# A change to a kernel

A Trainium2 kernel in raw Bass. Each change is traced through the code before it is run; then its result is given, and at the end why.

## The inputs

The reference program's inputs, by name, type and shape:

~~~text
x: float32 [3125, 128]
src: int32 [50000]
dst: int32 [50000]
edge_attr_64: float32 [50000, 64]
edge_type_6: int32 [50000]
L0_gnn_W1l: float32 [128, 128]
L0_gnn_b1: float32 [128]
L0_gnn_W1r: float32 [128, 128]
L0_gnn_W2l: float32 [128, 128]
L0_gnn_b2: float32 [128]
L0_gnn_W2r: float32 [128, 128]
L1_gnn_nw1: float32 [128, 128]
L1_gnn_nb1: float32 [128]
L1_gnn_nw2: float32 [128, 128]
L1_gnn_nb2: float32 [128]
L1_gnn_ew1: float32 [64, 128]
L1_gnn_eb1: float32 [128]
L1_gnn_ew2: float32 [128, 128]
L1_gnn_eb2: float32 [128]
L1_gnn_m0w1: float32 [384, 128]
L1_gnn_m0b1: float32 [128]
L1_gnn_m0w2: float32 [128, 128]
L1_gnn_m0b2: float32 [128]
L1_gnn_m1w1: float32 [384, 128]
L1_gnn_m1b1: float32 [128]
L1_gnn_m1w2: float32 [128, 128]
L1_gnn_m1b2: float32 [128]
L1_gnn_aw1: float32 [128, 128]
L1_gnn_ab1: float32 [128]
L1_gnn_aw2: float32 [128, 128]
L1_gnn_ab2: float32 [128]
L2_gnn_W_l: float32 [6, 128, 128]
L2_gnn_W_r: float32 [6, 128, 128]
L2_gnn_b: float32 [6, 128]
L2_gnn_emb: float32 [6, 128]
L2_gnn_gamma: float32 [128]
L2_gnn_beta: float32 [128]
L3_gnn_W: float32 [128, 128]
L3_gnn_b: float32 [128]
~~~

## The kernel

This version passes the check below. Parts that the changes do not touch are left out, as marked.

~~~python
from contextlib import ExitStack
import concourse.bass as bass
from concourse import mybir
from concourse.alu_op_type import AluOpType as ALU
F32 = mybir.dt.float32
I32 = mybir.dt.int32
ACT = mybir.ActivationFunctionType
AX_X = mybir.AxisListType.X
DVE_ENGINE = (mybir.EngineType.DVE,)
PE_ENGINE = (mybir.EngineType.PE,)
P = 128
N_NODES = 3125
N_EDGES = 50000
D = 128
D_EDGE = 64
TYPES = 6
# ... lines 17 to 23 stand in the diff
BODY = 16
HALF = BODY // 2
PAIRS = BODY // 2
ITERS = NCH // BODY
# ... lines 28 to 45 stand in the diff
        ("m0b2", D), ("m1b2", D), ("gamma", D), ("beta", D)]
def columns(parts):
    at, out = 0, {}
# ... lines 49 to 54 left out
SPREAD = ["m0b2", "m1b2", "gamma", "beta"]
def gnn_kernel(nc, src, dst, etype, x, ea, wpack, rows, out):
    ctx = ExitStack()
    with ctx:
        def sb(name, shape, dt=F32):
            return ctx.enter_context(nc.sbuf_tensor(name, shape, dt))
        def sem(name):
            return ctx.enter_context(nc.semaphore(name))
        rec_dram = nc.dram_tensor("records", (NS + EPAD - N_EDGES, REC), F32).ap()
        hb_dram = nc.dram_tensor("backward_messages", (2 * NS, HB), F32).ap()
        h1_dram = nc.dram_tensor("table_h1", (NPAD, D), F32).ap()
        uw_dram = [nc.dram_tensor(f"table_uw{m}", (NPAD, 2 * D), F32).ap() for m in range(2)]
# ... lines 67 to 73 stand in the diff
        spread = sb("bias_spread", [P, len(SPREAD), D])
        def W(name, lo=0, n=None):
            a, b = W_AT[name]
            return w_sb[:, a + lo:(a + lo + n if n else b)]
        def R(name):
            a, b = R_AT[name]
            return r_sb[0:1, a:b]
        iota128 = sb("iota128", [P, P])
        ident = sb("ident", [P, P])
        tri = sb("tri", [P, P])
        ones = sb("ones_sq", [P, P])
        iota_b = sb("iota_blocks", [P, NB])
# ... lines 86 to 92 stand in the diff
        l2_row = sb("l2_bias_row", [1, D])
        start = sb("first_chunks", [P, 2, NB])
        blkrow = sb("block_of_chunk", [1, 2, NCH], I32)
        dloc = sb("dst_local", [P, NCHX])
        sloc = sb("src_local", [P, NCHX])
        cw = sb("edge_weight", [P, NCHX])
        srcidx = sb("src_rows", [P, NCHX], I32)
        yidx = sb("y_rows", [P, NCHX], I32)
        posidx = sb("back_slots", [P, NCHX], I32)
        types1h = sb("types_onehot", [P, NCHX, TYPES])
# ... lines 103 to 108 stand in the diff
        small = sb("small", [P, 8, NB])
        ints = sb("small_ints", [P, 2, NB], I32)
        arena = sb("arena", [P, ARENA])
        top = [0]
        def take(n):
            top[0] += n
            assert top[0] <= ARENA
            return arena[:, top[0] - n:top[0]]
# ... lines 117 to 119 left out
        fld = take(4 * EC).rearrange("p (k e) -> p k e", k=4)
        tmp_f = take(3 * EC).rearrange("p (k e) -> p k e", k=3)
        rec_row = take(EC).bitcast(I32)
# ... lines 123 to 134 stand in the diff
        nA, nB, nC, nD = nodes
        gathered = take(PAIRS * 2 * 2 * D)
        gat_sb = gathered.rearrange("p (n k f) -> p n k f", n=PAIRS, k=2)
        nE = gathered[:, 0:NB * D].rearrange("p (b f) -> p b f", b=NB)
        table = take(NB * 2 * D)
# ... lines 140 to 158 stand in the diff
        consts = sem("consts")
# ... lines 160 to 178 stand in the diff
        y_out = [sem(f"y_out{h}") for h in range(8)]
# ... lines 180 to 191 left out
        S = {name: Stage(groups, taker) for name, groups, taker in [
            ("xT", GROUPS, "act"), ("aggT", GROUPS, "act"), ("h1", GROUPS, "act"), ("h1T", GROUPS, "act"),
            ("agg2T", GROUPS, "act"), ("o0", GROUPS, "dve"), ("x1T", GROUPS, "act"), ("nh", GROUPS, "act"),
            ("emb", GROUPS, "act"),
            ("uw0", TABLE_GROUPS, "act"), ("accT0", GROUPS, "act"), ("new0", GROUPS, "dve"),
            ("ah0", GROUPS, "act"), ("emb0", GROUPS, "act"),
# ... lines 198 to 212 left out
        class Linear:
            def __init__(self, name, number, rows_dram, index, counts=False, weighted=False, stored=0):
# ... lines 215 to 221 left out
                self.mm = sem(name + "_mm")
                self.added = sem(name + "_added")
        class Message:
            def __init__(self, m, stored):
# ... lines 226 to 229 left out
                self.loaded = [sem(f"m{m}_loaded{h}") for h in range(2)]
# ... lines 231 to 239 stand in the diff
                self.added = sem(f"m{m}_added")
# ... lines 241 to 246 stand in the diff
        pass_b = Linear("b", 1, h1_dram, srcidx, stored=16)
# ... lines 248 to 255 left out
        def _(sp):
# ... lines 257 to 259 left out
            sp.dma_start(w_sb[:, :], wpack).then_inc(w_in, 16)
            sp.dma_start(r_sb[:, :], rows).then_inc(w_in, 16)
            for k, name in enumerate(SPREAD):
# ... lines 263 to 295 stand in the diff
            for L in layers:
                sp.wait_ge(S[f"uw{L.m}"].out, S[f"uw{L.m}"].end)
# ... lines 298 to 312 stand in the diff
                    sp.dma_start(hb_in[:, q, :, :].rearrange("p c r -> p (c r)"),
                                 hb_by_lane[:, bass.ds(col, 4 * HB)]).then_inc(L.b_in[q], 16)
                for q in range(4):
                    load_quad(q, q * 4 * HB)
                with sp.Fori(0, LASTI) as i:
                    for q in range(4):
                        sp.wait_ge(L.b_mm, i * PAIRS + 2 * q + 2)
# ... lines 320 to 333 left out
        def _(pool):
# ... lines 335 to 347 left out
            pool.iota(pad_row, [[1, EC]], base=0, channel_multiplier=EC,
                      allow_small_or_imprecise_dtypes=True).then_inc(consts, 1)
# ... lines 350 to 373 stand in the diff
                        out=gat_sb[:, n, k, 0:wide], out_offset=None, in_=rows,
                        in_offset=bass.IndirectOffsetOnAxis(ap=gring[:, 2 * n + k:2 * n + k + 1], axis=0))\
# ... lines 376 to 431 left out
        def _(act):
            def evacuate(name, dst_t, func=ACT.Copy, bias=None):
                st = S[name]
                for g in range(GROUPS):
                    act.wait_ge(st.mm, st.mm0 + g + 1)
                    src_ps = banks[g % 4][:, 0:width(g)]
                    if bias is None:
# ... lines 439 to 444 stand in the diff
                act.wait_ge(norm_var, k + 1)
# ... lines 446 to 451 stand in the diff
            evacuate("h1T", nB)
# ... lines 453 to 457 left out
            for L in layers:
                m = L.m
                st = S[f"uw{m}"]
                for g in range(st.groups):
                    n = min(2, NB - 2 * g)
# ... lines 463 to 478 stand in the diff
                    act.wait_ge(L.sent[n], i * 32 + L.sent0)
# ... lines 480 to 492 stand in the diff
                    evacuate("emb0", nD, ACT.Identity, W("ab2"))
# ... lines 494 to 496 left out
            for b in range(NB):
                if b >= 8:
                    act.wait_ge(y_out[b % 8], 16 * (b // 8))
                for h, (lo, hi) in enumerate(((0, 4 * D), (4 * D, TYPES * D))):
                    act.wait_ge(st.mm, st.mm0 + 2 * b + h + 1)
# ... lines 502 to 510 left out
        def _(dve):
            links = [0]
            def link(ins):
                links[0] += 1
                ins.then_inc(chain, 1)
                dve.wait_ge(chain, links[0])
# ... lines 517 to 526 left out
            for key in range(2):
# ... lines 528 to 560 left out
                link(dve.scalar_tensor_tensor(out=tmp_f[:, 0, :], in0=tmp_f[:, 1, :], scalar=float(NCH),
                                              in1=tmp_f[:, 2, :], op0=ALU.mult, op1=ALU.add))
                if key == 0:
# ... lines 564 to 612 stand in the diff
            link(dve.tensor_copy(sloc[:, every], mc_i[:, 1, :]))
# ... lines 614 to 637 left out
            def linear(p):
                def hot(i, n):
                    for k in range(2):
                        col = i * BODY + (2 * n + k)
                        last = dve.tensor_scalar(onehot[:, n % 4, k, :], iota128[:, :], dloc[:, bass.ds(col, 1)],
                                                 cw[:, bass.ds(col, 1)] if p.weighted else None, ALU.is_equal,
                                                 *([ALU.mult] if p.weighted else []))
                    last.then_inc(p.onehot, 1)
# ... lines 646 to 664 left out
                dve.wait_ge(p.added, NCH)
            def message(L):
                def hot(i, n):
                    for k in range(2):
# ... lines 669 to 682 stand in the diff
                        dve.wait_ge(L.c6, i * BODY + 2 * n)
                        dve.tensor_tensor(c6, sum_ps[n % 2][:, 256:256 + 2 * TYPES].rearrange("p (k t) -> p k t", k=2),
                                          types1h[:, bass.ds(i * BODY + 2 * n, 2), :], ALU.mult).then_inc(L.c6, 1)
# ... lines 686 to 688 left out
                    if L.m == 0:
                        dve.wait_ge(L.c6, i * BODY + (2 * n + 1))
                        dve.tensor_reduce(cw[:, bass.ds(i * BODY + 2 * n, 2)], c6, AX_X, ALU.add).then_inc(L.c6, 1)
# ... lines 692 to 694 left out
                for h in range(2):
# ... lines 696 to 713 stand in the diff
                        dve.wait_ge(L.sent[k], i * 32 + (L.sent0 + 32))
                    list_half(pring, posidx, 0, i * BODY + BODY, L.pos_ready)
# ... lines 716 to 737 stand in the diff
                    add(i, PAIRS - 1, blks)
                dve.wait_ge(L.b_added, NCH)
            def norm(k, to):
# ... lines 741 to 745 left out
                dve.tensor_reduce(small[:, 1, :], nE, AX_X, ALU.add).then_inc(norm_var, 1)
# ... lines 747 to 794 left out
            dve.tensor_tensor(nC, acc[:, :, 0:D], nA, ALU.add).then_inc(ready["hT"], 1)
            dve.wait_ge(S["o3"].out, S["o3"].end)
            link(dve.tensor_tensor(nD, nD, nA, ALU.add))
            norm(4, nC).then_inc(out_done, 1)
# ... lines 799 to 814 stand in the diff
                if before >= 0:
                    last_stage = list(S.values())[before]
                    pe.wait_ge(last_stage.out, last_stage.end)
                for g in range(st.groups):
                    if g >= 4:
                        pe.wait_ge(st.out, st.out0 + g - 3)
                    emit(g, banks[g % 4]).then_inc(st.mm, 1)
# ... lines 822 to 843 left out
            def linear(p):
                with pe.Fori(0, ITERS) as i:
                    for n in range(PAIRS):
                        pe.wait_ge(p.onehot, i * PAIRS + (n + 1))
                        pe.wait_ge(p.added, i * BODY + 2 * max(n - 1, 0))
                        pe.wait_ge(p.gathered[n], i * 32 + (p.gathered0 + 32))
                        for k in range(2):
# ... lines 851 to 854 left out
                            last = pe.matmul(sum_ps[n % 2][:, k * 256:k * 256 + D], onehot[:, n % 4, k, :],
# ... lines 856 to 887 stand in the diff
                    pe.wait_ge(L.added, i * BODY + 2 * max(n - 1, 0))
                    for k in range(2):
                        if L.m == 0:
# ... lines 891 to 915 stand in the diff
                                             hb_in[:, n // 2, 2 * (n % 2) + k, :], start=True, stop=True)
                        last.then_inc(L.b_mm, 1)
# ... lines 918 to 984 left out
def kernel(**inputs):
# ... lines 986 to 989 left out
    def edge_list(v, fill):
        flat = np.full(EPAD, fill, v.dtype)
        flat[:N_EDGES] = v
# ... lines 993 to 999 stand in the diff
    for name in ("nw1", "nw2", "aw1", "aw2", "m0w2", "m1w2"):
# ... lines 1001 to 1006 left out
    for name, (lo, hi) in W_AT.items():
# ... lines 1008 to 1013 left out
    for name, (lo, hi) in R_AT.items():
# ... lines 1015 to 1017 left out
    ea = np.zeros((EPAD, D_EDGE), np.float32)
# ... lines 1019 to 1029 left out
~~~

## The check

Each version is built for the chip and then run in the instruction-level simulator with its race detector on. The run must end, and the outputs must be finite and agree with the reference within bounds. A version can fail by a data race, a semaphore race, a deadlock, NaN or inf, wrong values, a read of memory that it has not written, or a refusal by the build. The simulator fills memory that was never written with NaN and refuses most reads of bytes that still belong to an earlier tile.

## Change 1, to the kernel above

~~~diff
--- before.py
+++ after.py
@@ -17,7 +17,10 @@
 EPS = 1e-5
 NB = -(-N_NODES // P)
 NPAD = NB * P
-EC = -(-N_EDGES // P)
+SORT_GROUPS = 7
+SORT_BODY = 4 * SORT_GROUPS
+EC = -(-N_EDGES // P // SORT_BODY) * SORT_BODY
+SORT_ITERS = EC // SORT_BODY
 EPAD = EC * P
 NCH = -(-(N_EDGES + NB * (P - 1)) // P // 16) * 16
 NS = NCH * P
@@ -28,18 +31,16 @@
 LASTI = ITERS - 1
 NCHX = NCH + BODY
 FIELDS = 4
-REC = D_EDGE + FIELDS
+EW = 2 * D
+REC = EW + FIELDS
 HB = D + 2
 ACCW = D + TYPES
-PIECES = 8
-PIECE = -(-EC // PIECES)
-MCH = NCH // PIECES
 ARENA = 36800
 GROUPS = -(-NB // 4)
-assert NCH % BODY == 0 and NCH % PIECES == 0 and NCH // 4 <= P
+assert NCH % BODY == 0 and NCH // 4 <= P
 assert NCH * P >= N_EDGES + NB * (P - 1) - (P - 1)
 WEIGHTS = [("w1l", D), ("w1r", D), ("w2l", D), ("w2r", D), ("nw1", D), ("nw2", D), ("aw1", D), ("aw2", D),
-           ("ew1", D), ("ew2t", D), ("w3", D), ("m0w1", 3 * D), ("m0w2", D), ("m1w1", 3 * D), ("m1w2", D),
+           ("ewa", D), ("ewb", D), ("ew2t", D), ("w3", D), ("m0w1", 3 * D), ("m0w2", D), ("m1w1", 3 * D), ("m1w2", D),
            ("wl", TYPES * D), ("wr", TYPES * D), ("nb1", 1), ("nb2", 1), ("ab1", 1), ("ab2", 1), ("eb1", 1),
            ("eb2", 1)]
 ROWS = [("b1", D), ("b2", D), ("ab2", D), ("b3", D), ("m0b1", D), ("m1b1", D), ("lb", 2 * TYPES * D),
@@ -67,7 +68,7 @@
         y_dram = nc.dram_tensor("table_y", (NPAD * TYPES, D), F32).ap()
         x3_dram = nc.dram_tensor("table_x3", (NPAD, D), F32).ap()
         blk_dram = nc.dram_tensor("chunk_blocks", (2, NCH), I32).ap()
-        rec_by_lane = rec_dram[0:NS, :].rearrange("(p c) r -> p (c r)", p=P)
+        rec_by_lane = rec_dram[0:NS, :].rearrange("(p c) r -> p c r", p=P)
         hb_by_lane = hb_dram[0:NS, :].rearrange("(p c) r -> p (c r)", p=P)
         w_sb = sb("weights", [P, W_COLS])
         r_sb = sb("bias_rows", [1, R_COLS])
@@ -86,7 +87,7 @@
         iota_t = sb("iota_types", [P, TYPES])
         chunk_no = sb("chunk_no", [P, 4])
         eps_col = sb("eps_col", [P, 1])
-        we2 = sb("edge_to_hidden", [P, 2, 2, D])
+        we2 = sb("edge_to_hidden", [P, EW])
         wca = sb("node_to_table", [P, 2, 2, D])
         c_row = sb("hidden_bias_rows", [1, 2, D])
         wrs = sb("wr_sum", [P, D])
@@ -103,6 +104,7 @@
         invdeg = sb("inv_degree", [P, NB])
         indeg = sb("in_degree", [P, NB])
         icnt = sb("inv_type_count", [P, NB, TYPES])
+        srow = sb("sort_index_ring", [P, SORT_BODY], I32)
         gring = sb("gather_index_ring", [P, BODY], I32)
         pring = sb("scatter_index_ring", [P, BODY], I32)
         lane_row = sb("blank_slot_rows", [P, NCH])
@@ -123,12 +125,13 @@
         pad_row = take(EC)
         onehot_b = take(NB * (EC + 1)).rearrange("p (b e) -> p b e", b=NB)
         running = take(NB * (EC + 1)).rearrange("p (b e) -> p b e", b=NB)
-        staging = take(2 * PIECE * REC).rearrange("p (h e r) -> p h e r", h=2, r=REC)
-        rec_blank = arena[:, top[0]:top[0] + 26 * REC].rearrange("p (c r) -> p c r", r=REC)
-        take(26 * REC)
-        hb_blank = take(13 * HB).rearrange("p (c r) -> p c r", r=HB)
-        meta = onehot_b.rearrange("p b e -> p (b e)")[:, 0:2 * MCH * REC]\
-            .rearrange("p (h c r) -> p h c r", h=2, r=REC)
+        staging = take(SORT_BODY * REC).rearrange("p (e r) -> p e r", r=REC)
+        ea_sb = take(SORT_BODY * D_EDGE).rearrange("p (g f) -> p g f", g=SORT_GROUPS)
+        ea_t = take(2 * 2 * P).rearrange("p (n f) -> p n f", n=2)
+        hid_sb = take(2 * 4 * P).rearrange("p (n f) -> p n f", n=2)
+        rec_blank = take(REC)
+        hb_blank = take(HB)
+        meta = onehot_b.rearrange("p b e -> p (b e)")[:, 0:NCH * FIELDS].rearrange("p (c r) -> p c r", r=FIELDS)
         top[0] = 0
         acc = take(NB * ACCW).rearrange("p (b f) -> p b f", b=NB)
         nodes = [take(NB * D).rearrange("p (b f) -> p b f", b=NB) for _ in range(4)]
@@ -140,19 +143,17 @@
         lt = table.rearrange("p (b f) -> p b f", b=NB)
         y_ring = table[:, 0:8 * TYPES * D].rearrange("p (n f) -> p n f", n=8)
         onehot = take(4 * 2 * P).rearrange("p (n k f) -> p n k f", n=4, k=2)
-        ot_sb = take(2 * 2 * P).rearrange("p (n f) -> p n f", n=2)
-        eat_sb = take(2 * 2 * P).rearrange("p (n f) -> p n f", n=2)
-        hid_sb = take(2 * 2 * P).rearrange("p (n f) -> p n f", n=2)
+        ot_sb = take(4 * 2 * P).rearrange("p (n f) -> p n f", n=4)
         pre = take(2 * 2 * (2 * D + 2)).rearrange("p (n k f) -> p n k f", n=2, k=2)
         hf_sb = take(2 * 2 * D).rearrange("p (n k f) -> p n k f", n=2, k=2)
         hb_sb = take(PAIRS * 2 * HB).rearrange("p (n k f) -> p n k f", n=PAIRS, k=2)
-        rec_sb = take(2 * HALF * REC).rearrange("p (h c r) -> p h c r", h=2, r=REC)
+        e_sb = take(2 * HALF * D).rearrange("p (h c f) -> p h c f", h=2, f=D)
         hb_in = take(4 * 4 * HB).rearrange("p (q c r) -> p q c r", q=4, r=HB)
         c6 = take(2 * TYPES).rearrange("p (k t) -> p k t", k=2)
         def flat(node):
             return node.rearrange("p b f -> p (b f)")
         banks = [ctx.enter_context(nc.psum_tensor(f"bank{i}", [P, 512], F32)) for i in range(8)]
-        tr_ps, hid_ps, pre_ps, sum_ps = banks[0:2], banks[2:4], banks[4:6], banks[6:8]
+        tr_ps, pre_ps, sum_ps = banks[0:2], banks[2:6], banks[6:8]
         keys_in = sem("keys_in")
         x_in = sem("x_in")
         w_in = sem("w_in")
@@ -160,19 +161,26 @@
         const_links = sem("const_links")
         blanks = sem("blanks")
         blanks_out = sem("blanks_out")
+        hb_blanks_out = sem("hb_blanks_out")
         rank_tot = sem("rank_tot")
         rank_sum = sem("rank_sum")
         map_ready = sem("map_ready")
         map_out = sem("map_out")
         map_in = sem("map_in")
-        fields_in = [sem(f"fields_in{h}") for h in range(2)]
-        ea_in = [sem(f"ea_in{h}") for h in range(2)]
-        rec_out = [sem(f"rec_out{h}") for h in range(2)]
-        meta_in = [sem(f"meta_in{h}") for h in range(2)]
-        meta_used = sem("meta_used")
+        ranked = sem("ranked")
+        ea_in = [sem(f"ea_in{g}") for g in range(SORT_GROUPS)]
+        ea_turned = sem("ea_turned")
+        ea_turned_out = sem("ea_turned_out")
+        e_hid = sem("e_hid")
+        e_hid_out = sem("e_hid_out")
+        e_mm = sem("e_mm")
+        rec_ready = sem("rec_ready")
+        rec_out = [sem(f"rec_out{g}") for g in range(SORT_GROUPS)]
+        meta_in = sem("meta_in")
         lane_rows = sem("lane_rows")
         sort_done = sem("sort_done")
         fold_mm = sem("fold_mm")
+        folded = sem("folded")
         chain = sem("vector_chain")
         tables = sem("tables_stored")
         waits_passed = sem("waits_passed")
@@ -231,9 +239,8 @@
                 self.onehot = sem(f"m{m}_onehot")
                 self.turned = sem(f"m{m}_turned")
                 self.turned_out = sem(f"m{m}_turned_out")
-                self.hid = sem(f"m{m}_hid")
-                self.hid_out = sem(f"m{m}_hid_out")
                 self.pre = sem(f"m{m}_pre")
+                self.half = sem(f"m{m}_half_summed")
                 self.summed = sem(f"m{m}_summed")
                 self.relu = sem(f"m{m}_relu")
                 self.mm = sem(f"m{m}_mm")
@@ -241,6 +248,8 @@
                 self.c6 = sem(f"m{m}_c6")
                 self.b_in = [sem(f"b{m}_in{q}") for q in range(4)]
                 self.b_onehot = sem(f"b{m}_onehot")
+                self.b_squares = sem(f"b{m}_squares")
+                self.b_onehot_dve = sem(f"b{m}_onehot_by_vector")
                 self.b_mm = sem(f"b{m}_mm")
                 self.b_added = sem(f"b{m}_added")
         pass_a = Linear("a", 0, x, srcidx, counts=True)
@@ -263,33 +272,32 @@
                 a, b = R_AT[name]
                 sp.dma_start(spread[:, k, :], rows[0:1, a:b].to_broadcast([P, D])).then_inc(w_in, 16)
             sp.wait_ge(blanks, 3)
-            for k in range(NCH // 26):
-                sp.dma_start(rec_by_lane[:, k * 26 * REC:(k + 1) * 26 * REC],
-                             rec_blank.rearrange("p c r -> p (c r)")).then_inc(blanks_out, 16)
-            for s in range(PIECES):
-                h, lo, hi = s % 2, s * PIECE, min((s + 1) * PIECE, EC)
-                if s >= 2:
-                    sp.wait_ge(rec_out[h], 16 * PIECE * (s // 2))
-                sp.dma_start(staging[:, h, 0:hi - lo, 0:D_EDGE],
-                             ea.rearrange("(p e) f -> p e f", p=P)[:, lo:hi, :]).then_inc(ea_in[h], 16)
-            for k in range(NCH // 13):
-                sp.dma_start(hb_by_lane[:, k * 13 * HB:(k + 1) * 13 * HB],
-                             hb_blank.rearrange("p c r -> p (c r)")).then_inc(blanks_out, 16)
+            sp.dma_start(rec_by_lane, rec_blank.unsqueeze(1).to_broadcast([P, NCH, REC])).then_inc(blanks_out, 16)
+            def load_features(g, col):
+                sp.dma_start(ea_sb[:, g, :],
+                             ea.rearrange("(p e) f -> p (e f)", p=P)[:, bass.ds(col, 4 * D_EDGE)])\
+                    .then_inc(ea_in[g], 16)
+            for g in range(SORT_GROUPS):
+                load_features(g, g * 4 * D_EDGE)
+            sp.dma_start(hb_by_lane.rearrange("p (c r) -> p c r", r=HB),
+                         hb_blank.unsqueeze(1).to_broadcast([P, NCH, HB])).then_inc(hb_blanks_out, 16)
+            with sp.Fori(0, SORT_ITERS - 1) as i:
+                for g in range(SORT_GROUPS):
+                    sp.wait_ge(ea_turned, i * SORT_GROUPS + (g + 1))
+                    load_features(g, (i + 1) * (SORT_BODY * D_EDGE) + g * 4 * D_EDGE)
             sp.wait_ge(map_ready, 2)
             for k in range(2):
                 sp.dma_start(blk_dram[k].rearrange("(q c) -> q c", c=4),
                              ints[0:NCH // 4, k, 0:4]).then_inc(map_out, 16)
             sp.wait_ge(map_out, 32)
             sp.dma_start(blkrow[0:1, :, :], blk_dram.rearrange("(a k) c -> a k c", a=1)).then_inc(map_in, 16)
-            sp.wait_ge(rec_out[0], 16 * PIECE * (PIECES // 2))
-            sp.wait_ge(rec_out[1], 16 * (EC - PIECE * (PIECES // 2)))
-            for s in range(PIECES):
-                if s >= 2:
-                    sp.wait_ge(meta_used, s - 1)
-                sp.dma_start(meta[:, s % 2, :, :].rearrange("p c r -> p (c r)"),
-                             rec_by_lane[:, s * MCH * REC:(s + 1) * MCH * REC]).then_inc(meta_in[s % 2], 16)
+            for g in range(SORT_GROUPS):
+                sp.wait_ge(rec_out[g], 64 * SORT_ITERS)
+            for k in range(4):
+                part = slice(k * NCH // 4, (k + 1) * NCH // 4)
+                sp.dma_start(meta[:, part, :], rec_by_lane[:, part, EW:REC]).then_inc(meta_in, 16)
             sp.wait_ge(sort_done, 1)
-            sp.wait_ge(blanks_out, 16 * (NCH // 26 + NCH // 13))
+            sp.wait_ge(hb_blanks_out, 16)
             sp.dma_start(nA, x.rearrange("(b p) f -> p b f", p=P)).then_inc(x_in, 16)
             sp.wait_ge(S["h1"].out, S["h1"].end)
             sp.dma_start(h1_dram.rearrange("(b p) f -> p b f", p=P), nD).then_inc(tables, 16)
@@ -298,15 +306,15 @@
                 table_v = uw_dram[L.m].rearrange("(b p) f -> p b f", p=P)
                 sp.dma_start(table_v[:, :, 0:D], lt[:, :, D:2 * D]).then_inc(tables, 16)
                 sp.dma_start(table_v[:, :, D:2 * D], lt[:, :, 0:D]).then_inc(tables, 16)
-                def load_half(h, col):
-                    sp.dma_start(rec_sb[:, h, :, :].rearrange("p c r -> p (c r)"),
-                                 rec_by_lane[:, bass.ds(col, HALF * REC)]).then_inc(L.loaded[h], 16)
+                def load_half(h, chunk):
+                    sp.dma_start(e_sb[:, h, :, :], rec_by_lane[:, bass.ds(chunk, HALF), L.m * D:(L.m + 1) * D])\
+                        .then_inc(L.loaded[h], 16)
                 for h in range(2):
-                    load_half(h, h * HALF * REC)
+                    load_half(h, h * HALF)
                 with sp.Fori(0, LASTI) as i:
                     for h in range(2):
-                        sp.wait_ge(L.turned, i * PAIRS + 4 * h + 4)
-                        load_half(h, (i + 1) * (BODY * REC) + h * HALF * REC)
+                        sp.wait_ge(L.half, i * PAIRS + (4 * h + 4))
+                        load_half(h, (i + 1) * BODY + h * HALF)
                 for n in range(PAIRS):
                     sp.wait_ge(L.sent[n], L.sent0 + PER_PASS)
                 def load_quad(q, col):
@@ -350,24 +358,24 @@
             pool.iota(lane_row[:, :], [[1, NCH]], base=NS, channel_multiplier=NCH,
                       allow_small_or_imprecise_dtypes=True).then_inc(lane_rows, 1)
             pool.wait_ge(const_links, 4)
-            pool.memset(rec_blank[:, :, D_EDGE + 1:D_EDGE + 2], -1.0).then_inc(blanks, 1)
-            pool.memset(hb_blank[:, :, D:D + 1], -1.0).then_inc(blanks, 1)
+            pool.memset(rec_blank[:, EW + 1:EW + 2], -1.0).then_inc(blanks, 1)
+            pool.memset(hb_blank[:, D:D + 1], -1.0).then_inc(blanks, 1)
             pool.affine_select(out=ident[:, :], in_=ident[:, :], compare_op=ALU.not_equal, fill=1.0,
                                base=0, pattern=[[-1, P]], channel_multiplier=1).then_inc(consts, 1)
             pool.affine_select(out=tri[:, :], in_=ones[:, :], compare_op=ALU.is_ge, fill=0.0,
                                base=-1, pattern=[[1, P]], channel_multiplier=-1).then_inc(consts, 1)
             pool.memset(small[:, 7, :], 1.0).then_inc(blanks, 1)
-            pool.wait_ge(blanks_out, 16 * (NCH // 26))
-            for s in range(PIECES):
-                h, lo, hi = s % 2, s * PIECE, min((s + 1) * PIECE, EC)
-                pool.wait_ge(fields_in[h], s // 2 + 1)
-                pool.wait_ge(ea_in[h], 16 * (s // 2 + 1))
-                for e in range(lo, hi):
-                    pool.indirect_dma_start(
-                        out=rec_dram, out_offset=bass.IndirectOffsetOnAxis(ap=rec_row[:, e:e + 1], axis=0),
-                        in_=staging[:, h, e - lo, :], in_offset=None).then_inc(rec_out[h], 16)
             def passed():
                 pool.sem_inc(waits_passed, 1)
+            pool.wait_ge(blanks_out, 16)
+            with pool.Fori(0, SORT_ITERS) as i:
+                for g in range(SORT_GROUPS):
+                    pool.wait_ge(rec_ready, i * SORT_GROUPS + (g + 1))
+                    passed()
+                    for e in range(4 * g, 4 * g + 4):
+                        pool.indirect_dma_start(
+                            out=rec_dram, out_offset=bass.IndirectOffsetOnAxis(ap=srow[:, e:e + 1], axis=0),
+                            in_=staging[:, e, :], in_offset=None).then_inc(rec_out[g], 16)
             def gather(p, rows, n, wide):
                 for k in range(2):
                     pool.indirect_dma_start(
@@ -439,6 +447,31 @@
                         act.activation(span(dst_t, g), src_ps, func).then_inc(st.out, 1)
                     else:
                         act.activation(span(dst_t, g), src_ps, func, bias=bias).then_inc(st.out, 1)
+            def onehots_by_source(L):
+                mine = [n for n in range(PAIRS) if n % 4 != 3]
+                def squares(i, at):
+                    n = mine[at]
+                    act.wait_ge(L.b_onehot, i * len(mine) + max(at - 2, 0))
+                    act.wait_ge(L.b_in[n // 2], i * 16 + 16)
+                    for k in range(2):
+                        last = act.activation(ot_sb[:, n % 4, k * P:(k + 1) * P], iota128[:, :], ACT.Square,
+                                              scale=-1.0, bias=hb_in[:, n // 2, 2 * (n % 2) + k, D:D + 1])
+                    last.then_inc(L.b_squares, 1)
+                def relu_of(i, at):
+                    n = mine[at]
+                    act.wait_ge(L.b_squares, i * len(mine) + (at + 1))
+                    act.wait_ge(L.b_mm, i * PAIRS + max(n - 3, 0))
+                    act.activation(onehot[:, n % 4, :, :].rearrange("p k f -> p (k f)"), ot_sb[:, n % 4, :],
+                                   ACT.Relu, scale=-1.0, bias=ones[:, 0:1]).then_inc(L.b_onehot, 1)
+                act.wait_ge(L.mm, NCH // 2)
+                act.wait_ge(L.onehot, NCH // 2 + 2)
+                act.wait_ge(L.turned, NCH // 2 + 1)
+                with act.Fori(0, ITERS) as i:
+                    for at in range(len(mine)):
+                        squares(i, at)
+                        if at:
+                            relu_of(i, at - 1)
+                    relu_of(i, len(mine) - 1)
             def norm(k):
                 act.wait_ge(norm_centred, k + 1)
                 act.activation(flat(nE), flat(nD), ACT.Square).then_inc(norm_squared, 1)
@@ -446,6 +479,26 @@
                 act.activation(small[:, 2, :], small[:, 1, :], ACT.Sqrt, bias=eps_col[:, 0:1],
                                scale=1.0 / D).then_inc(norm_std, 1)
             act.wait_ge(consts, 8)
+            act.wait_ge(w_in, 16 * (2 + len(SPREAD)))
+            act.wait_ge(fold_mm, 1)
+            for m in range(2):
+                act.activation(wca[:, m, 0, :], W(f"m{m}w1", 2 * D, D), ACT.Copy)
+                act.activation(wca[:, m, 1, :], W(f"m{m}w1", 0, D), ACT.Copy)
+                act.activation(c_row[0:1, m, :], banks[1][0:1, 256 + m * D:256 + (m + 1) * D], ACT.Copy)
+            act.activation(we2[:, :], banks[1][:, 0:EW], ACT.Copy).then_inc(folded, 1)
+            def features_out(i, g):
+                act.wait_ge(ea_turned, i * SORT_GROUPS + (g + 1))
+                act.wait_ge(e_hid, i * SORT_GROUPS + max(g - 1, 0))
+                act.activation(ea_t[:, g % 2, :], banks[g % 2][:, 0:2 * P], ACT.Copy).then_inc(ea_turned_out, 1)
+            def hidden_out(i, g):
+                act.wait_ge(e_hid, i * SORT_GROUPS + (g + 1))
+                act.wait_ge(e_mm, i * SORT_GROUPS + max(g - 1, 0))
+                act.activation(hid_sb[:, g % 2, :], banks[2 + g % 2][:, :], ACT.Relu, bias=W("eb1"))\
+                    .then_inc(e_hid_out, 1)
+            with act.Fori(0, SORT_ITERS) as i:
+                for g in range(SORT_GROUPS):
+                    features_out(i, g)
+                    hidden_out(i, g)
             evacuate("xT", nB)
             evacuate("aggT", nC)
             evacuate("h1", nD, ACT.Relu)
@@ -463,16 +516,10 @@
                     act.wait_ge(st.mm, st.mm0 + g + 1)
                     act.activation(lt[:, 2 * g:2 * g + n, :].rearrange("p b f -> p (b f)"),
                                    banks[g % 4][:, 0:n * 2 * D], ACT.Copy).then_inc(st.out, 1)
-                def turned_out(i, n):
-                    act.wait_ge(L.turned, i * PAIRS + (n + 1))
-                    act.wait_ge(L.pre, i * PAIRS + max(n - 1, 0))
-                    act.activation(ot_sb[:, n % 2, :], tr_ps[n % 2][:, 0:2 * P], ACT.Copy)
-                    act.activation(eat_sb[0:D_EDGE, n % 2, :], tr_ps[n % 2][0:D_EDGE, 2 * P:4 * P], ACT.Copy)\
+                def turned_out(n, count):
+                    act.wait_ge(L.turned, count + 1)
+                    act.activation(ot_sb[:, n % 4, :], tr_ps[n % 2][:, 0:2 * P], ACT.Copy)\
                         .then_inc(L.turned_out, 1)
-                def hidden_out(i, n):
-                    act.wait_ge(L.hid, i * PAIRS + (n + 1))
-                    act.activation(hid_sb[:, n % 2, :], hid_ps[n % 2][:, 0:2 * P], ACT.Relu, bias=W("eb1"))\
-                        .then_inc(L.hid_out, 1)
                 def relu(i, n):
                     act.wait_ge(L.summed, i * PAIRS + (n + 1))
                     act.wait_ge(L.mm, i * PAIRS + max(n - 1, 0))
@@ -480,13 +527,15 @@
                     act.activation(hf_sb[:, n % 2, :, :], pre[:, n % 2, :, 0:D], ACT.Relu)
                     act.activation(hb_sb[:, n, :, :], pre[:, n % 2, :, D:2 * D + 2], ACT.Relu)\
                         .then_inc(L.relu, 1)
+                turned_out(0, 0)
                 with act.Fori(0, ITERS) as i:
                     for n in range(PAIRS):
-                        turned_out(i, n)
-                        hidden_out(i, n)
+                        act.wait_ge(L.mm, i * PAIRS + max(n - 2, 0))
+                        turned_out(n + 1, i * PAIRS + (n + 1))
                         if n:
                             relu(i, n - 1)
                     relu(i, PAIRS - 1)
+                onehots_by_source(L)
                 evacuate(f"accT{m}", nB)
                 evacuate(f"ah{m}", nB, ACT.Relu, W("ab1"))
                 if m == 0:
@@ -564,49 +613,42 @@
                     link(dve.tensor_copy(fld[:, 3, :], tmp_f[:, 0, :]))
                 else:
                     link(dve.tensor_tensor(tmp_f[:, 0, :], tmp_f[:, 0, :], pad_row, ALU.add))
-                    link(dve.tensor_copy(rec_row, tmp_f[:, 0, :]))
-            for s in range(PIECES):
-                h, lo, hi = s % 2, s * PIECE, min((s + 1) * PIECE, EC)
-                if s >= 2:
-                    dve.wait_ge(rec_out[h], 16 * PIECE * (s // 2))
-                dve.tensor_copy(staging[:, h, 0:hi - lo, D_EDGE:REC].rearrange("p e r -> p r e"),
-                                fld[:, :, lo:hi]).then_inc(fields_in[h], 1)
-                if s == 1:
-                    shape = [P, 4, NB - 1]
-                    cmp = running.rearrange("p b e -> p (b e)")[:, 0:4 * (NB - 1)].rearrange("p (c b) -> p c b", c=4)
-                    for key in range(2):
-                        link(dve.tensor_tensor(cmp, start[:, key, 1:NB].unsqueeze(1).to_broadcast(shape),
-                                               chunk_no[:, :].unsqueeze(2).to_broadcast(shape), ALU.is_le))
-                        link(dve.tensor_reduce(small[:, 0, 0:4], cmp, AX_X, ALU.add))
-                        dve.tensor_copy(ints[:, key, 0:4], small[:, 0, 0:4]).then_inc(map_ready, 1)
-                    dve.wait_ge(w_in, 16 * (2 + len(SPREAD)))
-                    for m in range(2):
-                        dve.tensor_copy(wca[:, m, 0, :], W(f"m{m}w1", 2 * D, D))
-                        dve.tensor_copy(wca[:, m, 1, :], W(f"m{m}w1", 0, D))
-                        dve.wait_ge(fold_mm, m + 1)
-                        dve.tensor_copy(we2[:, m, :, :],
-                                        banks[2 + m][:, 0:D].unsqueeze(1).to_broadcast([P, 2, D]))
-                        dve.tensor_tensor(c_row[0:1, m, :], banks[2 + m][0:1, 256:256 + D], R(f"m{m}b1"), ALU.add)
-                    dve.tensor_reduce(wrs[:, :], W("wr").rearrange("p (t f) -> p f t", t=TYPES), AX_X, ALU.add)
-                    link(dve.tensor_reduce(l2_row[0:1, :], R("lb").rearrange("p (t f) -> p f t", t=2 * TYPES),
-                                           AX_X, ALU.add))
-                    link(dve.memset(cw[:, :], 0.0))
-                    link(dve.memset(yidx[:, :], 0))
-                    link(dve.memset(srcidx[:, :], 0))
-                    link(dve.memset(posidx[:, :], 0))
-                    link(dve.memset(dloc[:, :], -1.0))
-                    link(dve.memset(sloc[:, :], 0.0))
+                    dve.tensor_copy(rec_row, tmp_f[:, 0, :]).then_inc(ranked, 1)
+                    dve.wait_ge(ranked, 1)
+            with dve.Fori(0, SORT_ITERS) as i:
+                for g in range(SORT_GROUPS):
+                    dve.wait_ge(rec_out[g], i * 64)
+                    dve.tensor_copy(srow[:, 4 * g:4 * g + 4], rec_row[:, bass.ds(i * SORT_BODY + 4 * g, 4)])
+                    dve.tensor_copy(staging[:, 4 * g:4 * g + 4, EW:REC].rearrange("p e r -> p r e"),
+                                    fld[:, :, bass.ds(i * SORT_BODY + 4 * g, 4)])
+                    dve.wait_ge(e_mm, i * SORT_GROUPS + (g + 1))
+                    for k in range(2):
+                        last = dve.tensor_copy(staging[:, 4 * g + k:4 * g + 4:2, 0:EW],
+                                               banks[4 + 2 * (g % 2) + k][:, :].rearrange("p (e f) -> p e f", e=2))
+                    last.then_inc(rec_ready, 1)
+            shape = [P, 4, NB - 1]
+            cmp = running.rearrange("p b e -> p (b e)")[:, 0:4 * (NB - 1)].rearrange("p (c b) -> p c b", c=4)
+            for key in range(2):
+                link(dve.tensor_tensor(cmp, start[:, key, 1:NB].unsqueeze(1).to_broadcast(shape),
+                                       chunk_no[:, :].unsqueeze(2).to_broadcast(shape), ALU.is_le))
+                link(dve.tensor_reduce(small[:, 0, 0:4], cmp, AX_X, ALU.add))
+                dve.tensor_copy(ints[:, key, 0:4], small[:, 0, 0:4]).then_inc(map_ready, 1)
+            dve.tensor_reduce(wrs[:, :], W("wr").rearrange("p (t f) -> p f t", t=TYPES), AX_X, ALU.add)
+            dve.tensor_reduce(l2_row[0:1, :], R("lb").rearrange("p (t f) -> p f t", t=2 * TYPES), AX_X, ALU.add)
+            dve.memset(cw[:, :], 0.0)
+            dve.memset(yidx[:, :], 0)
+            dve.memset(srcidx[:, :], 0)
+            dve.memset(posidx[:, :], 0)
+            dve.memset(dloc[:, :], -1.0)
+            link(dve.memset(sloc[:, :], 0.0))
             mc_i = running.rearrange("p b e -> p (b e)")[:, 0:2 * NCH].bitcast(I32).rearrange("p (k c) -> p k c", k=2)
             mc_f = running.rearrange("p b e -> p (b e)")[:, 2 * NCH:5 * NCH].rearrange("p (k c) -> p k c", k=3)
-            for s in range(PIECES):
-                part = slice(s * MCH, (s + 1) * MCH)
-                dve.wait_ge(meta_in[s % 2], 16 * (s // 2 + 1))
-                fields = meta[:, s % 2, :, D_EDGE:REC].rearrange("p c r -> p r c")
-                dve.tensor_copy(mc_f[:, 0, part], fields[:, 0, :])
-                dve.tensor_copy(dloc[:, part], fields[:, 1, :])
-                dve.tensor_copy(mc_f[:, 1, part], fields[:, 2, :])
-                dve.tensor_copy(mc_f[:, 2, part], fields[:, 3, :]).then_inc(meta_used, 1)
-            dve.wait_ge(meta_used, PIECES)
+            dve.wait_ge(meta_in, 64)
+            fields = meta.rearrange("p c r -> p r c")
+            dve.tensor_copy(mc_f[:, 0, :], fields[:, 0, :])
+            dve.tensor_copy(dloc[:, 0:NCH], fields[:, 1, :])
+            dve.tensor_copy(mc_f[:, 1, :], fields[:, 2, :])
+            link(dve.tensor_copy(mc_f[:, 2, :], fields[:, 3, :]))
             every = slice(0, NCH)
             link(dve.tensor_copy(srcidx[:, every], mc_f[:, 0, :]))
             link(dve.tensor_scalar(mc_i[:, 1, :], srcidx[:, every], P - 1, None, ALU.bitwise_and))
@@ -669,14 +711,23 @@
                         last = dve.tensor_scalar(onehot[:, n % 4, k, :], iota128[:, :],
                                                  dloc[:, bass.ds(i * BODY + (2 * n + k), 1)], None, ALU.is_equal)
                     last.then_inc(L.onehot, 1)
-                def total(i, n):
-                    dve.wait_ge(L.pre, i * PAIRS + (n + 1))
+                def half_total(i, n):
+                    if n % 4 == 0:
+                        dve.wait_ge(L.loaded[n // 4], i * 16 + 16)
                     dve.wait_ge(L.gathered[n], i * 32 + (L.gathered0 + 32))
                     dve.wait_ge(L.relu, i * PAIRS + max(n - 1, 0))
                     dve.tensor_copy(pre[:, n % 2, :, 2 * D], sloc[:, bass.ds(i * BODY + 2 * n, 2)])
-                    dve.tensor_tensor(pre[:, n % 2, :, 0:2 * D],
-                                      pre_ps[n % 2][:, :].rearrange("p (k f) -> p k f", k=2),
-                                      gat_sb[:, n, :, :], ALU.add).then_inc(L.summed, 1)
+                    c = 2 * (n % 4)
+                    dve.tensor_tensor(pre[:, n % 2, :, 0:2 * D].rearrange("p k (d f) -> p k d f", d=2),
+                                      gat_sb[:, n, :, :].rearrange("p k (d f) -> p k d f", d=2),
+                                      e_sb[:, n // 4, c:c + 2, :].unsqueeze(2).to_broadcast([P, 2, 2, D]),
+                                      ALU.add).then_inc(L.half, 1)
+                def total(i, n):
+                    dve.wait_ge(L.half, i * PAIRS + (n + 1))
+                    dve.wait_ge(L.pre, i * PAIRS + (n + 1))
+                    dve.tensor_tensor(pre[:, n % 2, :, 0:2 * D], pre[:, n % 2, :, 0:2 * D],
+                                      pre_ps[n % 4][:, :].rearrange("p (k f) -> p k f", k=2),
+                                      ALU.add).then_inc(L.summed, 1)
                 def add(i, n, blks):
                     dve.wait_ge(L.mm, i * PAIRS + (n + 1))
                     if L.m == 0:
@@ -696,18 +747,22 @@
                     list_half(gring, srcidx, h, h * HALF, L.idx_ready)
                 list_half(pring, posidx, 0, 0, L.pos_ready)
                 hot(0, 0)
+                hot(0, 1)
                 with dve.Fori(0, ITERS) as i:
                     blks = block_numbers(1, i)
+                    half_total(i, 0)
                     for n in range(PAIRS):
                         total(i, n)
                         if n:
                             add(i, n - 1, blks)
+                        if n < PAIRS - 1:
+                            half_total(i, n + 1)
                         if n == 4:
                             list_half(gring, srcidx, 0, i * BODY + BODY, L.idx_ready)
                             for k in range(4, PAIRS):
                                 dve.wait_ge(L.sent[k], i * 32 + L.sent0)
                             list_half(pring, posidx, 1, i * BODY + HALF, L.pos_ready)
-                        hot(i, n + 1)
+                        hot(i, n + 2)
                     add(i, PAIRS - 1, blks)
                     list_half(gring, srcidx, 1, i * BODY + (BODY + HALF), L.idx_ready)
                     for k in range(4):
@@ -716,22 +771,20 @@
                 dve.wait_ge(L.added, NCH)
             def backward(L):
                 def hot(i, n):
-                    if n % 2 == 0:
-                        dve.wait_ge(L.b_in[n // 2], i * 16 + 16)
+                    dve.wait_ge(L.b_in[n // 2], i * 16 + 16)
                     for k in range(2):
                         last = dve.tensor_scalar(onehot[:, n % 4, k, :], iota128[:, :],
                                                  hb_in[:, n // 2, 2 * (n % 2) + k, D:D + 1], None, ALU.is_equal)
-                    last.then_inc(L.b_onehot, 1)
+                    last.then_inc(L.b_onehot_dve, 1)
                 def add(i, n, blks):
                     dve.wait_ge(L.b_mm, i * PAIRS + (n + 1))
                     for k in range(2):
                         add_chunk(L.b_added, i * BODY + (2 * n + k), blks[2 * n + k], HB,
                                   sum_ps[n % 2][:, k * 256:k * 256 + HB])
                 with dve.Fori(0, ITERS) as i:
-                    hot(i, 0)
                     blks = block_numbers(0, i)
                     for n in range(PAIRS):
-                        if n < PAIRS - 1:
+                        if n % 4 == 2:
                             hot(i, n + 1)
                         if n:
                             add(i, n - 1, blks)
@@ -799,16 +852,55 @@
         @block.tensor
         def _(pe):
             pe.wait_ge(consts, 8)
+            pe.wait_ge(w_in, 16 * (2 + len(SPREAD)))
+            for m in range(2):
+                w1b = W(f"m{m}w1", D, D)
+                pe.matmul(banks[1][:, m * D:(m + 1) * D], W("ew2t"), w1b, start=True, stop=True)
+                row = banks[1][0:1, 256 + m * D:256 + (m + 1) * D]
+                pe.matmul(row, W("eb2"), w1b, start=True, stop=False)
+                last = pe.matmul(row, ones[0:1, 0:1], R(f"m{m}b1"), start=False, stop=True)
+            last.then_inc(fold_mm, 1)
             for key in range(2):
                 pe.wait_ge(rank_tot, key + 1)
                 pe.matmul(banks[0][:, 0:NB], tri[:, :], small[:, 0, :], start=True, stop=True)
                 pe.matmul(banks[0][:, 64:64 + NB], ones[:, :], small[:, 0, :], start=True, stop=True)\
                     .then_inc(rank_sum, 1)
-            pe.wait_ge(w_in, 16 * (2 + len(SPREAD)))
-            for m in range(2):
-                pe.matmul(banks[2 + m][:, 0:D], W("ew2t"), W(f"m{m}w1", D, D), start=True, stop=True)
-                pe.matmul(banks[2 + m][0:1, 256:256 + D], W("eb2"), W(f"m{m}w1", D, D), start=True, stop=True)\
-                    .then_inc(fold_mm, 1)
+            pe.wait_ge(ranked, 1)
+            pe.wait_ge(folded, 1)
+            def features(i, g):
+                pe.wait_ge(ea_in[g], i * 16 + 16)
+                pe.wait_ge(ea_turned_out, i * SORT_GROUPS + max(g - 1, 0))
+                for k in range(2):
+                    last = pe.transpose(banks[g % 2][:, k * P:(k + 1) * P],
+                                        ea_sb[:, g, k * 2 * D_EDGE:(k + 1) * 2 * D_EDGE], ident[:, :])
+                last.then_inc(ea_turned, 1)
+            def hidden(i, g):
+                pe.wait_ge(ea_turned_out, i * SORT_GROUPS + (g + 1))
+                pe.wait_ge(e_hid_out, i * SORT_GROUPS + max(g - 1, 0))
+                pe.matmul(banks[2 + g % 2][:, 0:2 * P], W("ewa"), ea_t[:, g % 2, :], start=True, stop=True)
+                pe.matmul(banks[2 + g % 2][:, 2 * P:4 * P], W("ewb"), ea_t[:, g % 2, :], start=True, stop=True)\
+                    .then_inc(e_hid, 1)
+            def own_part(i, g):
+                pe.wait_ge(e_hid_out, i * SORT_GROUPS + (g + 1))
+                pe.wait_ge(rec_ready, i * SORT_GROUPS + max(g - 1, 0))
+                for k in range(2):
+                    for j in range(2):
+                        last = pe.matmul(banks[4 + 2 * (g % 2) + k][:, j * EW:(j + 1) * EW],
+                                         hid_sb[:, g % 2, (2 * k + j) * P:(2 * k + j + 1) * P], we2[:, :],
+                                         start=True, stop=True)
+                last.then_inc(e_mm, 1)
+            def sort_body(i, prev):
+                for g in range(SORT_GROUPS):
+                    features(i, g)
+                    if g:
+                        own_part(i, g - 1)
+                    elif prev is not None:
+                        own_part(prev, SORT_GROUPS - 1)
+                    hidden(i, g)
+            sort_body(0, None)
+            with pe.Fori(0, SORT_ITERS - 1) as j:
+                sort_body(j + 1, j)
+            own_part(SORT_ITERS - 1, SORT_GROUPS - 1)
             def groups(name, emit):
                 st = S[name]
                 before = list(S).index(name) - 1
@@ -856,32 +948,21 @@
                                              gat_sb[:, n, k, 0:D], start=True, stop=True)
                         last.then_inc(p.mm, 1)
             def message(L):
-                def turned(i, n):
-                    pe.wait_ge(L.onehot, i * PAIRS + (n + 1))
-                    pe.wait_ge(L.turned_out, i * PAIRS + max(n - 1, 0))
-                    if n % 4 == 0:
-                        pe.wait_ge(L.loaded[n // 4], i * 16 + 16)
+                def turned(n, count):
+                    pe.wait_ge(L.onehot, count + 1)
+                    if n:
+                        pe.wait_ge(L.turned_out, count - 1)
                     for k in range(2):
-                        pe.transpose(tr_ps[n % 2][:, k * P:(k + 1) * P], onehot[:, n % 4, k, :], ident[:, :])
+                        last = pe.transpose(tr_ps[n % 2][:, k * P:(k + 1) * P], onehot[:, n % 4, k, :], ident[:, :])
+                    last.then_inc(L.turned, 1)
+                def local_part(i, n, blks):
+                    pe.wait_ge(L.turned_out, i * PAIRS + (n + 1))
+                    pe.wait_ge(L.summed, i * PAIRS + max(n - 3, 0))
                     for k in range(2):
-                        last = pe.transpose(tr_ps[n % 2][0:D_EDGE, (2 + k) * P:(3 + k) * P],
-                                            rec_sb[:, n // 4, 2 * (n % 4) + k, 0:D_EDGE], ident[:, :])
-                    last.then_inc(L.turned, 1)
-                def hidden(i, n):
-                    pe.wait_ge(L.turned_out, i * PAIRS + (n + 1))
-                    pe.wait_ge(L.hid_out, i * PAIRS + max(n - 1, 0))
-                    pe.matmul(hid_ps[n % 2][:, 0:2 * P], W("ew1")[0:D_EDGE, :], eat_sb[0:D_EDGE, n % 2, :],
-                              start=True, stop=True).then_inc(L.hid, 1)
-                def before_relu(i, n, blks):
-                    pe.wait_ge(L.hid_out, i * PAIRS + (n + 1))
-                    pe.wait_ge(L.summed, i * PAIRS + max(n - 1, 0))
-                    for k in range(2):
-                        o = pre_ps[n % 2][:, k * 2 * D:(k + 1) * 2 * D]
-                        pe.matmul(o, hid_sb[:, n % 2, k * P:(k + 1) * P],
-                                  we2[:, L.m, :, :].rearrange("p a f -> p (a f)"), start=True, stop=False)
-                        last = pe.matmul(o, ot_sb[:, n % 2, k * P:(k + 1) * P],
+                        last = pe.matmul(pre_ps[n % 4][:, k * 2 * D:(k + 1) * 2 * D],
+                                         ot_sb[:, n % 4, k * P:(k + 1) * P],
                                          lt[:, bass.ds(blks[2 * n + k], 1), :].rearrange("p a f -> p (a f)"),
-                                         start=False, stop=True)
+                                         start=True, stop=True)
                     last.then_inc(L.pre, 1)
                 def sums(i, n, blks):
                     pe.wait_ge(L.relu, i * PAIRS + (n + 1))
@@ -891,25 +972,28 @@
                             if k == 0:
                                 pe.wait_ge(L.c6, i * BODY + 2 * max(n - 1, 0))
                             pe.matmul(sum_ps[n % 2][:, 256 + k * TYPES:256 + (k + 1) * TYPES],
-                                      ot_sb[:, n % 2, k * P:(k + 1) * P],
+                                      ot_sb[:, n % 4, k * P:(k + 1) * P],
                                       icnt[:, bass.ds(blks[2 * n + k], 1), :].rearrange("p a t -> p (a t)"),
                                       start=True, stop=True)
                         last = pe.matmul(sum_ps[n % 2][:, k * D:(k + 1) * D], onehot[:, n % 4, k, :],
                                          hf_sb[:, n % 2, k, :], start=True, stop=True)
                     last.then_inc(L.mm, 1)
+                turned(0, 0)
                 with pe.Fori(0, ITERS) as i:
                     blks = block_numbers(1, i)
                     for n in range(PAIRS):
-                        turned(i, n)
-                        hidden(i, n)
-                        before_relu(i, n, blks)
+                        turned(n + 1, i * PAIRS + (n + 1))
+                        local_part(i, n, blks)
                         if n:
                             sums(i, n - 1, blks)
                     sums(i, PAIRS - 1, blks)
             def backward(L):
                 with pe.Fori(0, ITERS) as i:
                     for n in range(PAIRS):
-                        pe.wait_ge(L.b_onehot, i * PAIRS + (n + 1))
+                        if n % 4 == 3:
+                            pe.wait_ge(L.b_onehot_dve, i * 2 + (n // 4 + 1))
+                        else:
+                            pe.wait_ge(L.b_onehot, i * (PAIRS - 2) + (n - n // 4 + 1))
                         pe.wait_ge(L.b_added, i * BODY + 2 * max(n - 1, 0))
                         for k in range(2):
                             last = pe.matmul(sum_ps[n % 2][:, k * 256:k * 256 + HB], onehot[:, n % 4, k, :],
@@ -993,7 +1077,8 @@
         return flat.reshape(P, EC)
     parts = {
         "w1l": a["L0_gnn_W1l"].T, "w1r": a["L0_gnn_W1r"].T, "w2l": a["L0_gnn_W2l"].T, "w2r": a["L0_gnn_W2r"].T,
-        "ew1": a["L1_gnn_ew1"], "ew2t": a["L1_gnn_ew2"].T, "w3": a["L3_gnn_W"].T,
+        "ewa": a["L1_gnn_ew1"], "ewb": np.concatenate([np.zeros_like(a["L1_gnn_ew1"]), a["L1_gnn_ew1"]]),
+        "ew2t": a["L1_gnn_ew2"].T, "w3": a["L3_gnn_W"].T,
         "wl": a["L2_gnn_W_l"].transpose(1, 0, 2).reshape(D, TYPES * D),
         "wr": a["L2_gnn_W_r"].transpose(1, 0, 2).reshape(D, TYPES * D),
     }
~~~

### Trace

1. Hunks in order.
- Constants: SORT_GROUPS 7, SORT_BODY 28, EC, EPAD, REC = 260, `ewa`/`ewb`.
- DRAM view `rec_by_lane` 3-D; `we2` [P, 256]; new `srow`.
- Arena: `staging`, `ea_sb`, `ea_t`, `hid_sb`, blanks, `meta`; second layout `ot_sb` ×4, `e_sb`; `pre_ps` = banks 2-5.
- Semaphores: sort set, `ranked`, `folded`, `half`, `b_squares`, `b_onehot_dve`.
- SP: broadcast blanks, feature loop, meta loads, `load_half`.
- Pool: looped scatters with `passed()`.
- ACT: fold copies, sort evacuations, one-hots by source, `turned_out` one pair ahead.
- DVE: sort loop, `half_total`/`total`, fewer links and waits.
- PE: fold, sort pipeline, message without hidden layer and without the `loaded` wait.
- Host: `ewa`, `ewb`.

2. Sizes. -50000//128 = -391, //28 = -14, so EC = 392, SORT_ITERS = 14, EPAD = 50176. NCH stays 416, ITERS 26. The last feature load starts at 13·1792 + 6·256 = 24832 and ends at 25088 = 392·64. Pad rows number 176, and the table has NS + 176 rows.

3. Space. Second layout in floats: 3350 + 12800 + 4096 + 6400 + 1024 + 1024 + 1032 + 512 + 2080 + 2048 + 2080 + 12 = 36458, below 36800. First layout, printed takes: 3528 + 19650 + 7280 + 1792 + 512 + 1024 + 390 = 34176; 2624 floats remain for left-out lines 117-119, room for six EC rows. Outside the arena: ewb +512 B, we2 -1024 B, srow +112 B, so it shrinks. Semaphores grow by 17; the total cannot be formed.

4. Fold. Bank 1 takes both products in columns 0-255 and rows in 256-511. Does `start=True` destroy earlier results? The Trainium skill's PSUM page says it clears bits, not data. The row pair `start=True` then `start=False` is adjacent, so the second adds. ACT reads after `fold_mm`, and PE reuses bank 1 only after `folded`. ACT's earlier copies precede the one that increments in strict FIFO.

5. Feature mapping. The transpose of `ea_sb[:, g, k*128:...]` puts edge 2k on rows 0-63 and 2k+1 on 64-127. `ewa` yields edges 0, 2; `ewb` yields 1, 3. Hidden blocks are 0, 2, 1, 3; own_part k=0 gives edges 0, 2, and `staging[:, 4*g+k:4*g+4:2]` stores them there. This matches. `ewa` needs zero rows 64-127; its packing is left out.

6. Odd group count: does bank parity break at g=6 to next g=0, both bank 0? features(1,0) waits `ea_turned_out` ≥ 7, covering group 6. hidden(1,0) waits `e_hid_out` ≥ 7; features_out(1,0) waits `e_hid` ≥ 7; hidden_out(1,0) waits `e_mm` ≥ 7; own_part(1,0) waits `rec_ready` ≥ 7. For g=2 each waits 7i+1, covering g=0. All close.

7. Sort deadlock? hidden_out(1,0) needs own_part(0,6), which PE issues before hidden(1,0). own_part(0,6) needs `e_hid_out` 7 and `rec_ready` 5, both already reachable. At the end, own_part(13,6) is issued after the loop and gives e_mm 98. SP reloads on `ea_turned`; it does not wait for the map before the loop ends, and DVE makes the map after the sort. No cycle.

8. Scatters. DVE waits `rec_out[g]` ≥ 64i before rewriting `srow` and `staging`; four DMAs of 16 make 64. SP waits 896 = 64·14 before metadata, and DVE waits the full 64 of `meta_in`. `meta` overlays `onehot_b`, last used before `ranked`. `rec_row` is read after `dve.wait_ge(ranked, 1)`. Does `passed()` shift a counted wait? No printed line waits on `waits_passed`; lines 376-431 are left out.

9. DVE's removed `w_in` wait: who orders `W("wr")`? DVE waited `e_mm`, incremented by PE after its own `w_in` wait. Closed. The unlinked memsets end in a linked one on an in-order queue.

10. Message one-hots. DVE starts with hot 0 and 1; hot(n+2) uses slot (n-2)%4, and add(n-1) has waited mm ≥ 8i+n. At n=0 the previous trip's add(7) covers it. The last hot column is 419 < 432. Totals are 210 for `onehot` and 209 for `turned`, equal to ACT's waits. `ot_sb` slot for n+1 was pair n-3, covered by mm ≥ 8i+n-2.

11. `pre` and banks. half_total(n) waits relu ≥ n-1, so pair n-2 is read. local_part(n) writes `pre_ps[n%4]` after summed ≥ n-3, freeing pair n-4. half_total(n+1) needs relu n, which needs summed n, already issued. `e_sb` is reloaded after half 4h+4. The broadcast gives e to both halves, as the old duplicated `we2` did. The three free dims fit the 3-D tensor_tensor patterns.

12. The old PE `loaded` wait also ordered PE behind SP's wait on `S["uw"].out`. Now turned(0,0) itself waits only for `onehot` ≥ 1 before it writes bank 0. The uw stage has 13 groups; group 12 is in bank 0, group 9 in bank 1, and `groups` itself waits only to out 9. Does anything stop the transpose while ACT still evacuates bank 0? `local_part` reads of `lt` are safe through ACT's in-order `turned_out`. For the bank, one deciding place is PE's calling sequence between the uw stage and `message`, in lines 918-984, which are left out. This stays open.

13. Backward. mine = 0,1,2,4,5,6. Square(s - j), then Relu(1 - sq), gives an exact one-hot, and -1 gives zeros. squares(at) waits `b_onehot` at-2, freeing the slot of at-3. relu_of(n) waits b_mm n-3. PE thresholds are n=0,1,2,4,5,6 → 1..6, and n=3,7 → 1,2 of the vector semaphore. hot(7) comes after add(4), so pair 3 is read. PE's extra turned(8) on slot 0 is covered by turned ≥ 209.

14. Blanks: `rec_blank` column EW+1 is set to -1; the zero fill is in left-out lines. `hb_blanks_out` 16 is awaited before `nA` overwrites the arena.

15. Weighing: every printed ring and count closes. The riskiest new access is the first transpose into bank 0 after the table stage (step 12). An explicit wait on the uw stage's end there would close it. The sort's parity risk is closed by `pe.wait_ge(ea_turned_out, i * SORT_GROUPS + max(g - 1, 0))`. No printed line establishes a fault, so the forecast is a pass, with the race as the main alternative.

Verdict before the run: it passes the check (chance of passing: 66 in 100).

### Result

The version failed with a data race.

~~~text
PsumBankConflict: PSUM bank conflict (core 0): PE WRITE(bank7) and the earlier DVE READ(bank7) both use PSUM bank 7, partitions 0-31, and nothing orders them: the earlier instruction is DVE instruction #4257 and engine PE is only synchronized with DVE instructions through #4254.
Prior Instruction I-4152 : DVE TensorTensor out=[dt.float32@arena_set:R[DVE_tmp_4157][[36800, 128], [1, 128]]] in=[dt.float32@arena_set:R[DVE_tmp_4157][[36800, 128], [1, 128]], dt.float32@bank7_set+128:[[512, 128], [1, 128]]] op=AluOpType.add  update:S[m0_added]++1
Current Instruction I-7322 :  PE Matmult wait:S[b0_added]>=R[PE_tmp_7313] out=[dt.float32@bank7_set:[[512, 128], [1, 130]]] in=[dt.float32@arena_set+34626:[[36800, 128], [1, 130]], dt.float32@arena_set+26902:[[36800, 128], [1, 128]]] start_tensor_calc=True stop_tensor_calc=True tile_size=(128, 128) tile_position=(0, 0) 
~~~

## Trying a fix

The message sets DVE's `m0_added` add, reading bank 7 at offset 128 (pair 7, k=1), against a PE matmul of `backward` writing bank 7 (pair 1). PE is synchronized with DVE only through #4254; the read is #4257. The matmul's `b0_added` wait is for 0 in the first trip. Formerly `b_onehot` came from DVE, behind `dve.wait_ge(L.added, NCH)`. Now ACT supplies pairs 0 to 2, waiting for `mm` 208, `onehot` 210 and `turned` 209. The last `hot` follows `add(i, 6)`, so bank 6 is covered, but `add(i, PAIRS - 1)` comes later. The change to `pe.wait_ge(L.b_onehot, ...)` set it off. PE needs `L.added` at 416 before its first write; waiting there leaves ACT free and serves both layers. Other printed ring handovers close.

~~~diff
--- before.py
+++ after.py
@@ -989,4 +989,5 @@
                     sums(i, PAIRS - 1, blks)
             def backward(L):
+                pe.wait_ge(L.added, NCH)
                 with pe.Fori(0, ITERS) as i:
                     for n in range(PAIRS):
~~~

Both `sum_ps` banks are free once `L.added` reaches 416, and DVE's earlier reads precede that last increment in queue order. DVE reaches it from `mm` 208 alone, which PE has already issued, so no cycle arises; no space or semaphore is added. The remaining risk is a second fault in the backward handover between ACT and DVE or in a later, unprinted stage. The printed backward counts close, so a pass is likely. Chance of passing: 85 in 100.

The patched version passed the check.

The run confirms that this wait suffices; the patched version was not run on a chip. It cures the fault and gives up only the overlap of pair 0's matmuls with DVE's last adds. "PE needs `L.added` at 416 before its first write" is too strict: pair 0 writes bank 6, whose last reads precede the last `hot` of `message`, and ACT has waited for that `hot`. Only the write of pair 1 to bank 7 needs 416, so the wait could stand before pair 1, or in ACT before its one-hot loop. "DVE reaches it from `mm` 208 alone" is false for layer 0: `dve.wait_ge(L.c6, i * BODY + 2 * n)` also stands there, though DVE itself raises `c6`.

## Why change 1 failed

The Trainium skill's PSUM page decides the case: two engines in one bank and quadrant at once collide, and colliding reads return mostly wrong data. Before the change, every backward one-hot came from DVE behind its wait for all 416 adds. In `message`, PE's own last wait on `L.added` stops at 412. A chip is exposed, though the DMA work before `b_in` probably makes the overlap rare.

The trace in hindsight. Step 13 is incomplete, though what it states holds. It checked PE's one-hot thresholds, slot reuse and, of the handover from `message`, only the extra transpose on one-hot slot 0. It never asked who had last read `sum_ps`. The removed `last.then_inc(L.b_onehot, 1)` in DVE's `hot`, beside the surviving `dve.wait_ge(L.added, NCH)`, was the printed sign; the vector semaphore gives PE that order only from pair 3 of the first trip on. Writing down `b_added` ≥ 0 at n=0 and n=1 would have exposed it.

Step 15's "every printed ring and count closes" is therefore false, and so is its "No printed line establishes a fault". Its lead suspicion, bank 0 after the table stage in step 12, was the wrong place: the patched version adds nothing there and passes.

To carry over. When production of an operand moves from one engine to another, list every order the old producer's semaphore carried, and check the first trip of the consumer loop against the last PSUM reads of the previous phase, where the loop's own waits start at 0.
